# Rebalancing the per-block head masking between ScalarE, VectorE and GpSimd, and moving the group-end partial-sum additions to GpSimd

A Trainium2 kernel in raw Bass, reviewed for correctness before it was run.

## The reference

~~~python
import numpy as np
import jax
import jax.numpy as jnp
def _softmax(x, axis=-1):
    return jax.nn.softmax(x, axis=axis)
def _gelu(x):
    return jax.nn.gelu(x, approximate=True)
def _silu(x):
    return jax.nn.silu(x)
def _sigmoid(x):
    return jax.nn.sigmoid(x)
def _layernorm(x, axis=-1, eps=1e-05):
    m = jnp.mean(x, axis=axis, keepdims=True)
    v = jnp.var(x, axis=axis, keepdims=True)
    return (x - m) / jnp.sqrt(v + eps)
def _scatter_add(tgt, idx, src, axis=0):
    return tgt.at[idx].add(src)
def _segment_sum(src, seg, n):
    return jax.ops.segment_sum(src, seg, n)
kernel_name = 'mk_adj_resnorm_d1_adj_r2_20b569'
def setup_inputs(seed: int=0):
    np.random.seed(seed)
    _w = jnp.asarray
    def _rec_inputs():
        import jax
        import jax.numpy as jnp
        _gk = jax.random.key(seed)
        x = 0.0002141 + 1 * jax.random.normal(jax.random.fold_in(_gk, 1), (8192, 128), jnp.float32)
        _a = jax.random.bernoulli(jax.random.fold_in(_gk, 2), 0.000976562, (8192, 8192))
        _a = jnp.logical_or(_a, jnp.swapaxes(_a, -1, -2))
        _a = jnp.logical_or(_a, jnp.eye(8192, dtype=bool))
        adj = _a.astype(jnp.int32)
        return (x, adj)
    x, adj = _rec_inputs()
    def _L0_gnn_setup():
        import jax, jax.numpy as jnp
        import numpy as np
        N, IN_DIM, OUT_DIM, K = (3072, 128, 32, 4)
        NEG_SLOPE = 0.2
        key = jax.random.key(seed)
        k1, k2, k3, k4 = jax.random.split(key, 4)
        h = jax.random.normal(k1, (N, IN_DIM), dtype=jnp.float32)
        adj = jax.random.randint(k2, (N, N), 0, 2, dtype=jnp.int32)
        W = jax.random.normal(k3, (OUT_DIM * K, IN_DIM), dtype=jnp.float32) * (1.414 / np.sqrt(IN_DIM))
        a = jax.random.normal(k4, (K, 2 * OUT_DIM), dtype=jnp.float32) * (1.414 / np.sqrt(OUT_DIM))
        return {'h': h, 'adj': adj, 'W': W, 'a': a}
    _L0_gnn_all = _L0_gnn_setup()
    _L0_gnn_in = {k: v for k, v in _L0_gnn_all.items() if k in ('W', 'a')}
    del _L0_gnn_all
    return {'x': x, 'adj': adj, 'L0_gnn_W': _L0_gnn_in['W'], 'L0_gnn_a': _L0_gnn_in['a']}
def reference(x, adj, L0_gnn_W, L0_gnn_a):
    import jax
    import jax.numpy as jnp
    def _L0_gnn_ref(h, adj, W, a):
        import jax, jax.numpy as jnp
        import numpy as np
        N, IN_DIM, OUT_DIM, K = (3072, 128, 32, 4)
        NEG_SLOPE = 0.2
        n = h.shape[0]
        Wh = (h @ W.T).reshape(n, K, OUT_DIM).transpose(1, 0, 2)
        a1 = a[:, :OUT_DIM]
        a2 = a[:, OUT_DIM:]
        score_src = jnp.einsum('knd,kd->kn', Wh, a1)[:, :, None]
        score_dst = jnp.einsum('knd,kd->kn', Wh, a2)[:, None, :]
        e = jax.nn.leaky_relu(score_src + score_dst, NEG_SLOPE)
        e = jnp.where((adj == 0)[None, :, :], -jnp.inf, e)
        alpha = jax.nn.softmax(e, axis=-1)
        alpha = jnp.nan_to_num(alpha, nan=0.0)
        h_prime = jnp.einsum('kij,kjd->kid', alpha, Wh)
        return h_prime.transpose(1, 0, 2).reshape(n, K * OUT_DIM)
    x = _layernorm(x + _L0_gnn_ref(x, adj, L0_gnn_W, L0_gnn_a), axis=-1)
    return x
_drawn_inputs = setup_inputs
def setup_inputs(seed=0):
    import zlib
    import numpy as np
    out = dict(_drawn_inputs(seed))
    spreads = {}
    factors = {}
    for name, (base, spread) in spreads.items():
        noise = np.random.default_rng([zlib.crc32(name.encode()), seed]).standard_normal(out[name].shape)
        drawn = base * np.exp(spread * noise) if base else spread * noise
        out[name] = jnp.asarray(drawn.astype(out[name].dtype))
    for name, factor in factors.items():
        out[name] = (out[name] * factor).astype(out[name].dtype)
    return out
~~~

## The kernel before

This version passed the check below.

~~~python
from contextlib import ExitStack
import concourse.bass as bass
from concourse import mybir
def gat_layernorm(nc, x, adj, W, a, out):
    fp32, bf16, fp16, i32 = mybir.dt.float32, mybir.dt.bfloat16, mybir.dt.float16, mybir.dt.int32
    ALU = mybir.AluOpType
    ACT = mybir.ActivationFunctionType
    AX = mybir.AxisListType
    P = 128
    N, D_IN = x.shape
    HEADS, D_OUT = a.shape[0], a.shape[1] // 2
    D_ALL = HEADS * D_OUT
    SLOPE, EPS = 0.2, 1e-5
    STEEP = 2.0 ** 40
    EXPONENT_BITS = 0x7F800000
    TINY = 1e-37
    IB = 4
    ROWS = IB * P
    GROUPS = N // ROWS
    JB = N // P
    TJ = 4
    OCT = 8
    OCTS = JB // OCT
    XT = N // ROWS
    NB = 4
    NM = 2 * NB
    HC = D_OUT + 1
    BP, FP = 3, 2
    BC, FC = BP * HC, FP * HC
    CH = BC + FC
    CHUNKS = IB * HEADS
    PER_BANK = 512 // CH
    BANKS = -(-CHUNKS // PER_BANK)
    USED = PER_BANK * CH
    ACT_HEADS = 3
    POOL_HEAD = 0
    DVE_HEAD = 3
    PC = D_ALL + 2 * HEADS
    ctx = ExitStack()
    with ctx:
        def sb(name, shape, dt):
            return ctx.enter_context(nc.sbuf_tensor(name, shape, dt))
        def sem(name):
            return ctx.enter_context(nc.semaphore(name))
        G_words = sb("G", [P, JB, HEADS * BC], bf16)
        G = G_words[:, :, :].rearrange("p j (h s c) -> p j h s c", h=HEADS, s=BP)
        F = sb("F", [P, JB, HEADS, FP, HC], fp16)
        M = sb("M", [P, JB, HEADS, FP, HC], fp16)
        s_all = sb("s_all", [P, 2, HEADS, ROWS], fp32)
        adj_t = sb("adj_t", [P, 2, IB, OCT * P], bf16)
        mask = sb("mask", [P, NM, ROWS], bf16)
        step = sb("step", [P, NB, ACT_HEADS, ROWS], bf16)
        T = sb("T", [P, NB, HEADS, ROWS], bf16)
        xr = sb("xr", [P, 2, IB, D_IN], fp32)
        res, y = xr[:, 0], xr[:, 1]
        T_words = T[:, :, :, :].rearrange("p n h r -> p (n h r)").bitcast(fp32)
        w_sb, identf, proj = T_words[:, 0:D_IN], T_words[:, D_IN:D_IN + P], T_words[:, D_IN + P:D_IN + P + PC]
        a_blk = sb("a_blk", [P, 2 * HEADS], fp32)
        identb = sb("identb", [P, P], bf16)
        zeros = sb("zeros", [P, 2], bf16)
        d_act = sb("d_act", [P, OCT, ACT_HEADS], fp32)
        d_dve = sb("d_dve", [P, OCT], fp32)
        s_row = T_words[0:HEADS, 512:512 + 2 * ROWS].rearrange("p (n r) -> p n r", n=2)
        sd = sb("sd", [P, JB, 2 * HEADS], fp32)
        d_steep, d_neg = sd[:, :, 0:HEADS], sd[:, :, HEADS:2 * HEADS]
        Bv, Fv = (s_all[:, 1, h, 0:JB * HEADS].rearrange("p (j h) -> p j h", h=HEADS) for h in range(2))
        alpha = sb("alpha", [P, JB, HEADS], fp32)
        beta = sb("beta", [P, JB, HEADS], fp32)
        d_part = sb("d_part", [P, HEADS], fp32)
        d_max = sb("d_max", [P, HEADS], fp32)
        wh_part = sb("wh_part", [P, 2 * XT], fp32)
        wh_big = sb("wh_big", [P, 2], fp32)
        sigma = sb("sigma", [P, 2], fp32)
        late = sb("late", [P, CHUNKS * CH], fp32)
        wide = late[:, 0:2 * TJ * HEADS * 2 * HC].rearrange("p (n t h k c) -> p n t h k c", n=2, t=TJ, h=HEADS, k=2)
        xT = late[:, 0:2 * ROWS].rearrange("p (n r) -> p n r", n=2)
        acc_sb = late[:, :].rearrange("p (k c) -> p k c", c=CH)
        rden = sb("rden", [P, IB, HEADS], fp32)
        stats = sb("stats", [P, IB, 6], fp32)
        mv = sb("mv", [P, IB, 2], fp32)
        rstd = sb("rstd", [P, IB], fp32)
        eps_t = sb("eps_t", [P, 1], fp32)
        half_t = sb("half_t", [P, IB], fp32)
        Wh = G_words[:, :, :].bitcast(fp32)[:, :, 0:D_ALL]
        bank = [ctx.enter_context(nc.psum_tensor(f"bank{n}", [P, 512], fp32)) for n in range(8)]
        acc, tr, sp = bank[0:BANKS], bank[BANKS:8], bank[BANKS - 2:BANKS]
        trb = [t[:, :].bitcast(bf16) for t in tr]
        sT = nc.dram_tensor("sT_scratch", [HEADS, N], fp32, kind="Internal").ap()
        x_v = x.rearrange("(t b p) f -> t p b f", b=IB, p=P)
        o_v = out.rearrange("(t b p) f -> t p b f", b=IB, p=P)
        adj_v = adj.rearrange("(g b p) (c n) -> g c p b n", b=IB, p=P, n=OCT * P)
        sT_v = sT.rearrange("h (t n) -> t h n", n=ROWS)
        consts_set = sem("consts_set")
        w_loaded = sem("w_loaded")
        x_loaded = [sem(f"x_loaded{n}") for n in range(2)]
        xT_psum = sem("xT_psum")
        xT_copied = sem("xT_copied")
        wT_psum = sem("wT_psum")
        proj_set = sem("proj_set")
        wh_psum = sem("wh_psum")
        wh_copied = sem("wh_copied")
        s_copied = sem("s_copied")
        s_stored = sem("s_stored")
        s_loaded = [sem(f"s_loaded{n}") for n in range(2)]
        d_part_set = sem("d_part_set")
        d_max_set = sem("d_max_set")
        args_set = sem("args_set")
        exps_set = sem("exps_set")
        wide_set = sem("wide_set")
        part_set = sem("part_set")
        f_set = sem("f_set")
        m_set = sem("m_set")
        rest1_set = sem("rest1_set")
        rest2_set = sem("rest2_set")
        adj_loaded = [sem(f"adj_loaded{n}") for n in range(2)]
        transposed = sem("transposed")
        mask_set = sem("mask_set")
        step_pool_set = sem("step_pool_set")
        step_set = sem("step_set")
        d_act_set = sem("d_act_set")
        d_dve_set = sem("d_dve_set")
        T_dve = sem("T_dve")
        T_act = sem("T_act")
        T_pool = sem("T_pool")
        early_done = sem("early_done")
        block_done = sem("block_done")
        acc_done = sem("acc_done")
        acc_dve = sem("acc_dve")
        acc_act = sem("acc_act")
        res_loaded = sem("res_loaded")
        var_set = sem("var_set")
        rstd_set = sem("rstd_set")
        y_set = sem("y_set")
        stored = sem("stored")
        dve_chain = sem("dve_chain")
        def chunks_of(b):
            return min(PER_BANK, CHUNKS - b * PER_BANK)
        def counts(eng, q, n):
            return [q + k + 1 if isinstance(q, int) else eng.snap(q + k + 1) for k in range(n)]
        block = ctx.enter_context(nc.Block())
        LEAD = NB
        def done(n):
            return n + LEAD
        @block.sync
        def _(sync):
            sync.sem_inc(stored, 16 * LEAD)
            sync.sem_inc(s_stored, 16 * LEAD)
            sync.dma_start(w_sb, W[:, :]).then_inc(w_loaded, 16)
            sync.wait_ge(consts_set, 1)
            for h in range(HEADS):
                for side in range(2):
                    sync.dma_start(a_blk[h * D_OUT:(h + 1) * D_OUT, side * HEADS + h:side * HEADS + h + 1],
                                   a[h:h + 1, side * D_OUT:(side + 1) * D_OUT].rearrange("o n -> n o")
                                   ).then_inc(w_loaded, 16)
            def x_tile(t, n, waits):
                if waits:
                    sync.wait_ge(xT_psum, t - 1)
                sync.dma_start(xr[:, n], x_v[t]).then_inc(x_loaded[n], 16)
            def s_store(t, n):
                sync.wait_ge(s_copied, done(t + 1))
                sync.dma_start(sT_v[t], s_row[:, n]).then_inc(s_stored, 16)
            x_tile(0, 0, False)
            x_tile(1, 1, False)
            with sync.Fori(0, XT // 2 - 1) as u:
                t = 2 * u
                for n in range(2):
                    x_tile(t + n + 2, n, True)
                    s_store(t + n, n)
            for n in range(2):
                s_store(XT - 2 + n, n)
            sync.wait_ge(s_stored, 16 * done(XT))
            def load_s(g, n):
                src = sT_v[g].unsqueeze(0).to_broadcast([P, HEADS, ROWS])
                sync.dma_start(s_all[:, n], src).then_inc(s_loaded[n], 16)
            load_s(0, 0)
            def group(g, n, first=False, last=False):
                if not first:
                    sync.wait_ge(y_set, done(g))
                    sync.dma_start(o_v[g - 1], y).then_inc(stored, 16)
                else:
                    sync.wait_ge(part_set, done(3 * (JB // TJ)))
                if not last:
                    load_s(g + 1, 1 - n)
                sync.dma_start(res, x_v[g]).then_inc(res_loaded, 16)
            group(0, 0, first=True)
            with sync.Fori(0, GROUPS // 2 - 1) as u:
                g = 2 * u + 1
                group(g, 1)
                group(g + 1, 0)
            group(GROUPS - 1, 1, last=True)
            sync.wait_ge(y_set, done(GROUPS))
            sync.dma_start(o_v[GROUPS - 1], y).then_inc(stored, 16)
            sync.wait_ge(stored, 16 * done(GROUPS))
        @block.gpsimd
        def _(pool):
            pool.sem_inc(T_pool, LEAD)
            for n in range(2):
                nc.gpsimd.dma_start(adj_t[:, n], adj_v[0, n]).then_inc(adj_loaded[n], 16)
            nc.gpsimd.memset(a_blk[:, :], 0.0)
            nc.gpsimd.memset(zeros[:, :], 0.0)
            nc.gpsimd.memset(eps_t[:, :], EPS)
            nc.gpsimd.memset(half_t[:, :], -0.5)
            nc.gpsimd.memset(identb[:, :], 0.0)
            nc.gpsimd.memset(identf, 0.0).then_inc(consts_set, 1)
            pool.wait_ge(consts_set, 1)
            nc.gpsimd.affine_select(out=identb[:, :], in_=identb[:, :], compare_op=ALU.not_equal, fill=1.0,
                                    base=0, pattern=[[-1, P]], channel_multiplier=1).then_inc(consts_set, 1)
            nc.gpsimd.affine_select(out=identf, in_=identf, compare_op=ALU.not_equal, fill=1.0,
                                    base=0, pattern=[[-1, P]], channel_multiplier=1).then_inc(consts_set, 1)
            pool.wait_ge(d_part_set, 1)
            nc.gpsimd.partition_all_reduce(d_max[:, :], d_part[:, :], P, bass.bass_isa.ReduceOp.max).then_inc(d_max_set, 1)
            pool.wait_ge(d_part_set, 2)
            nc.gpsimd.partition_all_reduce(wh_big[:, 1:2], wh_big[:, 0:1], P, bass.bass_isa.ReduceOp.max).then_inc(d_max_set, 1)
            with pool.Fori(0, JB // TJ // 2) as u:
                m = 2 * u
                for n in range(2):
                    pool.wait_ge(part_set, done(3 * m + n + 3))
                    nc.gpsimd.tensor_tensor(wide[:, n, :, :, 0], wide[:, n, :, :, 0], G[:, bass.ds((m + n) * TJ, TJ), :, 1, :],
                                            ALU.subtract).then_inc(rest2_set, 1)
            def load_tile(g, c, t, n):
                pool.wait_ge(transposed, (t - 1) * OCT)
                nc.gpsimd.dma_start(adj_t[:, n], adj_v[g, c]).then_inc(adj_loaded[n], 16)
            def inverse_deviation(g):
                pool.wait_ge(var_set, g + 1)
                nc.gpsimd.tensor_tensor(rstd[:, :], mv[:, :, 1], half_t[:, :], ALU.pow).then_inc(rstd_set, 1)
            def octet(g, o, half, load=True, next_group=False, rstd_of=None):
                if load:
                    g_next, o_next = (g + 1, 0) if next_group else (g, o + 1)
                    load_tile(g_next, o_next, g * OCTS + o + 1, 1 - half)
                nth = counts(pool, g * JB + o * OCT, OCT)
                for k in range(OCT):
                    pool.wait_ge(mask_set, nth[k])
                    pool.wait_ge(early_done, nth[k])
                    pool.wait_ge(step_pool_set, nth[k])
                    nc.gpsimd.tensor_tensor(T[:, k % NB, POOL_HEAD], step[:, k % NB, POOL_HEAD], mask[:, k % NM],
                                            ALU.mult).then_inc(T_pool, 1)
                    if k == 1 and rstd_of is not None:
                        inverse_deviation(rstd_of)
            def group(g, first=False, last=False):
                octet(g, 0, 0, load=not first)
                octet(g, 1, 1, rstd_of=None if first else g - 1)
                with pool.Fori(1, OCTS // 2 - 1) as u:
                    for half in range(2):
                        octet(g, 2 * u + half, half)
                octet(g, OCTS - 2, 0)
                octet(g, OCTS - 1, 1, load=not last, next_group=True)
            group(0, first=True)
            with pool.Fori(1, GROUPS - 1) as g:
                group(g)
            group(GROUPS - 1, last=True)
            inverse_deviation(GROUPS - 1)
        @block.scalar
        def _(act):
            for ready in (step_set, part_set, xT_copied, s_copied, acc_act):
                act.sem_inc(ready, LEAD)
            act.wait_ge(wT_psum, 1)
            nc.scalar.copy(proj, sp[0][:, 0:PC]).then_inc(proj_set, 1)
            with act.Fori(0, XT // 2) as u:
                t = 2 * u
                for n in range(2):
                    act.wait_ge(xT_psum, t + n + 1)
                    if n == 0:
                        act.wait_ge(wh_psum, done(t))
                    nc.scalar.copy(xT[:, n], tr[n][:, :]).then_inc(xT_copied, 1)
                for n in range(2):
                    act.wait_ge(wh_psum, done(t + n + 1))
                    act.wait_ge(s_stored, 16 * done(t))
                    nc.scalar.copy(s_row[:, n], sp[n][0:HEADS, :]).then_inc(s_copied, 1)
            act.wait_ge(args_set, 1)
            nc.scalar.activation(Bv[:, :, :], Bv[:, :, :], ACT.Exp)
            nc.scalar.activation(Fv[:, :, :], Fv[:, :, :], ACT.Exp, scale=SLOPE)
            nc.scalar.activation(alpha[:, :, :], alpha[:, :, :], ACT.Exp)
            nc.scalar.activation(beta[:, :, :], beta[:, :, :], ACT.Exp).then_inc(exps_set, 1)
            with act.Fori(0, JB // TJ // 2) as u:
                m = 2 * u
                for part, ready in ((0, wide_set), (1, rest1_set), (2, rest2_set)):
                    for n in range(2):
                        act.wait_ge(ready, m + n + 1)
                        blk = bass.ds((m + n) * TJ, TJ)
                        last = nc.scalar.copy(G[:, blk, :, part, :], wide[:, n, :, :, 0])
                        if part == 0:
                            last = nc.scalar.activation(F[:, blk, :, 0, :], wide[:, n, :, :, 1], ACT.Copy,
                                                        scale=sigma[:, 0:1])
                        last.then_inc(part_set, 1)
            def octet(g, o, n, after_first=None):
                nth = counts(act, g * JB + o * OCT, OCT)
                act.wait_ge(step_set, nth[0] + (LEAD - 1))
                nc.scalar.copy(d_act[:, :, :], d_steep[:, bass.ds(o * OCT, OCT), 0:ACT_HEADS]).then_inc(d_act_set, 1)
                act.wait_ge(d_act_set, g * OCTS + o + 1)
                for k in range(OCT):
                    act.wait_ge(T_act, nth[k])
                    act.wait_ge(T_pool, nth[k])
                    for h in range(ACT_HEADS):
                        last = nc.scalar.activation(step[:, k % NB, h], s_all[:, n, h], ACT.Sigmoid, scale=STEEP,
                                                    bias=d_act[:, k, h:h + 1])
                        if h == POOL_HEAD:
                            last.then_inc(step_pool_set, 1)
                    last.then_inc(step_set, 1)
                    if k == 0 and after_first is not None:
                        take_sums(after_first)
            def take_sums(g):
                act.wait_ge(acc_done, g + 1)
                act.wait_ge(y_set, done(g))
                for b in range(BANKS // 2, BANKS):
                    n_ch = chunks_of(b)
                    nc.scalar.copy(late[:, b * USED:b * USED + n_ch * CH], acc[b][:, 0:n_ch * CH]).then_inc(acc_act, 1)
            def group(g, n, first=False):
                act.wait_ge(s_loaded[n], 8 * (g + 2 - n))
                octet(g, 0, n, None if first else g - 1)
                with act.Fori(1, OCTS) as o:
                    octet(g, o, n)
            group(0, 0, first=True)
            with act.Fori(0, GROUPS // 2 - 1) as u:
                g = 2 * u + 1
                group(g, 1)
                group(g + 1, 0)
            group(GROUPS - 1, 1)
            take_sums(GROUPS - 1)
        @block.vector
        def _(dve):
            links = [0]
            def link(ins):
                links[0] += 1
                ins.then_inc(dve_chain, 1)
                return links[0]
            for ready in (T_act, T_dve, wh_copied, acc_dve, y_set):
                dve.sem_inc(ready, LEAD)
            with dve.Fori(0, XT // 2) as u:
                t = 2 * u
                for n in range(2):
                    dve.wait_ge(wh_psum, done(t + n + 1))
                    for half in range(2):
                        src = acc[2 * n + half][:, 0:2 * PC].rearrange("p (b c) -> p b c", b=2)
                        blk = bass.ds((t + n) * IB + 2 * half, 2)
                        nc.vector.tensor_copy(Wh[:, blk, :], src[:, :, 0:D_ALL])
                        nc.vector.tensor_reduce(wh_part[:, bass.ds(2 * (t + n) + half, 1)], src[:, :, 0:D_ALL], AX.XY,
                                                ALU.max, apply_absolute_value=True)
                        nc.vector.tensor_copy(sd[:, blk, :], src[:, :, D_ALL:PC]).then_inc(wh_copied, 1)
            dve.wait_ge(wh_copied, done(2 * XT))
            s_c, d_c = sd[:, :, 0:HEADS], sd[:, :, HEADS:2 * HEADS]
            nc.vector.tensor_reduce(d_part[:, :], d_c.rearrange("p j h -> p h j"), AX.X, ALU.max).then_inc(d_part_set, 1)
            dve.wait_ge(dve_chain, link(nc.vector.tensor_reduce(wh_big[:, 0:1], wh_part[:, :], AX.X, ALU.max)))
            nc.vector.tensor_scalar(wh_big[:, 0:1], wh_big[:, 0:1], 1.0, None, ALU.max).then_inc(d_part_set, 1)
            dve.wait_ge(d_max_set, 1)
            D_b = d_max[:, :].unsqueeze(1).to_broadcast([P, JB, HEADS])
            nc.vector.tensor_tensor(Bv[:, :, :], d_c, D_b, ALU.subtract)
            nc.vector.tensor_tensor(Fv[:, :, :], d_c, D_b, ALU.subtract)
            dve.wait_ge(dve_chain, link(nc.vector.tensor_tensor(alpha[:, :, :], s_c, D_b, ALU.add)))
            dve.wait_ge(dve_chain, link(nc.vector.scalar_tensor_tensor(
                beta[:, :, :], alpha[:, :, :], SLOPE, alpha[:, :, :], ALU.mult, ALU.max)))
            zs = late[:, 0:JB * HEADS].rearrange("p (j h) -> p j h", h=HEADS)
            dve.wait_ge(dve_chain, link(nc.vector.tensor_tensor(zs, alpha[:, :, :], beta[:, :, :], ALU.subtract)))
            dve.wait_ge(dve_chain, link(nc.vector.scalar_tensor_tensor(
                beta[:, :, :], alpha[:, :, :], SLOPE, beta[:, :, :], ALU.mult, ALU.subtract)))
            dve.wait_ge(dve_chain, link(nc.vector.tensor_scalar(d_steep, d_neg, STEEP, None, ALU.mult)))
            nc.vector.tensor_scalar(d_neg, d_neg, -1.0, None, ALU.mult)
            nc.vector.tensor_copy(alpha[:, :, :], zs).then_inc(args_set, 1)
            dve.wait_ge(d_max_set, 2)
            dve.wait_ge(dve_chain, link(nc.vector.tensor_scalar(
                sigma[:, 0:1].bitcast(i32), wh_big[:, 1:2].bitcast(i32), EXPONENT_BITS, None, ALU.bitwise_and)))
            dve.wait_ge(dve_chain, link(nc.vector.tensor_scalar(sigma[:, 1:2], sigma[:, 0:1], 2.0 ** -14, None, ALU.mult)))
            dve.wait_ge(dve_chain, link(nc.vector.reciprocal(sigma[:, 0:1], sigma[:, 1:2])))
            dve.wait_ge(exps_set, 1)
            nc.vector.tensor_scalar(beta[:, :, :], beta[:, :, :], sigma[:, 1:2], -1.0, ALU.mult, ALU.mult)
            def weigh(m, n):
                blk = bass.ds((m + n) * TJ, TJ)
                wh = Wh[:, blk, :].rearrange("p j (h c) -> p j h c", h=HEADS)
                for k, v in enumerate((Bv, Fv)):
                    vb = v[:, blk, :]
                    nc.vector.tensor_copy(wide[:, n, :, :, k, D_OUT], vb)
                    last = nc.vector.tensor_tensor(wide[:, n, :, :, k, 0:D_OUT], wh,
                                                   vb.unsqueeze(3).to_broadcast([P, TJ, HEADS, D_OUT]), ALU.mult)
                last.then_inc(wide_set, 1)
            dve.wait_ge(args_set, 1)
            with dve.Fori(0, JB // TJ // 2) as u:
                m = 2 * u
                dve.wait_ge(part_set, done(3 * m))
                for n in range(2):
                    weigh(m, n)
                for n in range(2):
                    dve.wait_ge(part_set, done(3 * m + n + 1))
                    blk = bass.ds((m + n) * TJ, TJ)
                    for t in range(TJ):
                        last = nc.vector.scalar_tensor_tensor(
                            F[:, (m + n) * TJ + t, :, 1, :], wide[:, n, t, :, 1], sigma[:, 0:1],
                            F[:, (m + n) * TJ + t, :, 0, :], ALU.mult, ALU.subtract)
                    last.then_inc(f_set, 1)
                    nc.vector.tensor_tensor(wide[:, n, :, :, 0], wide[:, n, :, :, 0], G[:, blk, :, 0, :],
                                            ALU.subtract).then_inc(rest1_set, 1)
            dve.wait_ge(f_set, JB // TJ)
            nc.vector.tensor_scalar(M[:, :, :, :, :], F[:, :, :, :, :], -1.0, None, ALU.mult).then_inc(m_set, 1)
            def take_mask(k, nth):
                dve.wait_ge(transposed, nth)
                nc.vector.tensor_scalar(mask[:, k % NM], trb[k % 2][:, 0:ROWS], 0.0, None,
                                        ALU.not_equal).then_inc(mask_set, 1)
            def octet(g, o, n, ahead=True):
                nth = counts(dve, g * JB + o * OCT, OCT + 1)
                dve.wait_ge(T_dve, nth[0] + (LEAD - 1))
                nc.vector.tensor_copy(d_dve[:, :], d_neg[:, bass.ds(o * OCT, OCT), DVE_HEAD]).then_inc(d_dve_set, 1)
                dve.wait_ge(d_dve_set, g * OCTS + o + 1)
                for k in range(OCT):
                    b = k % NB
                    dve.wait_ge(mask_set, nth[k])
                    dve.wait_ge(early_done, nth[k])
                    nc.vector.scalar_tensor_tensor(T[:, b, DVE_HEAD], s_all[:, n, DVE_HEAD], d_dve[:, k:k + 1],
                                                   mask[:, k % NM], ALU.is_ge, ALU.mult).then_inc(T_dve, 1)
                    if k + 1 < OCT or ahead:
                        take_mask(k + 1, nth[k + 1])
                    dve.wait_ge(block_done, nth[k])
                    dve.wait_ge(step_set, nth[k] + LEAD)
                    nc.vector.tensor_tensor(T[:, b, POOL_HEAD + 1:ACT_HEADS], step[:, b, POOL_HEAD + 1:],
                                            mask[:, k % NM].unsqueeze(1).to_broadcast([P, ACT_HEADS - 1, ROWS]),
                                            ALU.mult).then_inc(T_act, 1)
                    yield
            def finish(g):
                got = [0]
                def wait_last(ins):
                    got[0] += 1
                    ins.then_inc(dve_chain, 1)
                    dve.wait_ge(dve_chain, CHAIN0 + g * CHAIN_STEP + got[0])
                rows = bass.ds(g * IB, IB)
                def per_row(v, width):
                    return v.rearrange("p b h -> p (b h)").unsqueeze(2).to_broadcast([P, CHUNKS, width])
                top, low = acc_sb[:, :, 0:HC], acc_sb[:, :, BC:BC + HC]
                dve.wait_ge(acc_act, done((g + 1) * (BANKS - BANKS // 2)))
                dve.wait_ge(acc_dve, done((g + 1) * (BANKS // 2)))
                nc.vector.tensor_tensor(low, low, acc_sb[:, :, BC + HC:CH], ALU.add)
                wait_last(nc.vector.tensor_tensor(top, top, acc_sb[:, :, HC:2 * HC], ALU.add))
                yield
                wait_last(nc.vector.tensor_tensor(top, top, acc_sb[:, :, 2 * HC:BC], ALU.add))
                yield
                nc.vector.tensor_tensor(low, low, per_row(beta[:, rows, :], HC), ALU.mult)
                wait_last(nc.vector.tensor_tensor(top, top, per_row(alpha[:, rows, :], HC), ALU.mult))
                yield
                wait_last(nc.vector.tensor_tensor(top, top, low, ALU.add))
                yield
                wait_last(nc.vector.tensor_scalar(rden[:, :, :], top[:, :, D_OUT].rearrange("p (b h) -> p b h", h=HEADS),
                                                  TINY, None, ALU.max))
                wait_last(nc.vector.reciprocal(rden[:, :, :], rden[:, :, :]))
                dve.wait_ge(stored, 16 * done(g))
                wait_last(nc.vector.tensor_tensor(y.rearrange("p b (h c) -> p (b h) c", h=HEADS), top[:, :, 0:D_OUT],
                                                  per_row(rden[:, :, :], D_OUT), ALU.mult))
                yield
                dve.wait_ge(res_loaded, 16 * g + 16)
                wait_last(nc.vector.tensor_tensor(y, y, res, ALU.add))
                yield
                for b in range(IB):
                    last = nc.vector.bn_stats(stats[:, b], y[:, b])
                wait_last(last)
                yield
                for b in range(IB):
                    last = nc.vector.bn_aggr(mv[:, b], stats[:, b])
                wait_last(last)
                nc.vector.tensor_scalar(mv[:, :, 1], mv[:, :, 1], EPS, None, ALU.add).then_inc(var_set, 1)
                yield
                yield
                dve.wait_ge(rstd_set, g + 1)
                for b in range(IB):
                    last = nc.vector.tensor_scalar(y[:, b], y[:, b], mv[:, b, 0:1], rstd[:, b:b + 1],
                                                   ALU.subtract, ALU.mult)
                last.then_inc(y_set, 1)
            CHAIN0, CHAIN_STEP = links[0], 10
            def take_sums(g):
                dve.wait_ge(acc_done, g + 1)
                for b in range(BANKS // 2):
                    nc.vector.tensor_copy(late[:, b * USED:(b + 1) * USED], acc[b][:, 0:USED]).then_inc(acc_dve, 1)
            def group(g, n, first=False, last=False):
                dve.wait_ge(s_loaded[n], 8 * (g + 2 - n))
                steps = octet(g, 0, n)
                next(steps)
                if first:
                    for _ in steps:
                        pass
                else:
                    take_sums(g - 1)
                    closing = finish(g - 1)
                    for steps in (steps, octet(g, 1, n)):
                        for _ in steps:
                            next(closing, None)
                    for _ in closing:
                        pass
                with dve.Fori(1 if first else 2, OCTS - last) as o:
                    for _ in octet(g, o, n):
                        pass
                if last:
                    for _ in octet(g, OCTS - 1, n, ahead=False):
                        pass
            take_mask(0, 1)
            group(0, 0, first=True)
            with dve.Fori(0, GROUPS // 2 - 1) as u:
                g = 2 * u + 1
                group(g, 1)
                group(g + 1, 0)
            group(GROUPS - 1, 1, last=True)
            take_sums(GROUPS - 1)
            for _ in finish(GROUPS - 1):
                pass
        @block.tensor
        def _(pe):
            for ready in (early_done, block_done, wh_psum):
                pe.sem_inc(ready, LEAD)
            pe.wait_ge(consts_set, 3)
            pe.wait_ge(w_loaded, 16 * (1 + 2 * HEADS))
            nc.tensor.transpose(sp[0][:, 0:P], w_sb, identf)
            nc.tensor.matmul(sp[0][:, P:PC], w_sb, a_blk[:, :], start=True, stop=True).then_inc(wT_psum, 1)
            pe.wait_ge(proj_set, 1)
            with pe.Fori(0, XT // 2) as u:
                t = 2 * u
                for n in range(2):
                    pe.wait_ge(x_loaded[n], 8 * t + 16)
                    pe.wait_ge(xT_copied, done(t))
                    for b in range(IB):
                        last = nc.tensor.transpose(tr[n][:, b * P:(b + 1) * P], xr[:, n, b], identf)
                    last.then_inc(xT_psum, 1)
                for n in range(2):
                    pe.wait_ge(xT_copied, done(t + n + 1))
                    if n == 0:
                        pe.wait_ge(wh_copied, done(2 * t))
                        pe.wait_ge(s_copied, done(t))
                    for b in range(IB):
                        nc.tensor.matmul(acc[2 * n + b // 2][:, (b % 2) * PC:(b % 2 + 1) * PC],
                                         xT[:, n, b * P:(b + 1) * P], proj, start=True, stop=True)
                    nc.tensor.matmul(sp[n][0:HEADS, :], proj[:, D_ALL:D_ALL + HEADS], xT[:, n],
                                     start=True, stop=True).then_inc(wh_psum, 1)
            def transpose_block(pair, half, k, nth=None):
                b = k % 2
                pair, half = (pair + 1, 0) if half and k >= OCT else (pair, half + k // OCT)
                if k % OCT == 0:
                    pe.wait_ge(adj_loaded[half], 16 * pair + 16)
                if nth is not None:
                    pe.wait_ge(mask_set, nth[k - 2])
                for r in range(IB):
                    last = nc.tensor.transpose(trb[b][:, r * P:(r + 1) * P],
                                               adj_t[:, half, r, k % OCT * P:(k % OCT + 1) * P], identb[:, :])
                last.then_inc(transposed, 1)
            G_flat = G_words[:, :, :].rearrange("p j c -> p (j c)")
            F_flat = F[:, :, :, :, :].rearrange("p j h s c -> p (j h s c)")
            M_flat = M[:, :, :, :, :].rearrange("p j h s c -> p (j h s c)")
            def chunk(r, h):
                n = r * HEADS + h
                return acc[n // PER_BANK], n % PER_BANK * CH
            def add_block(g_at, f_at, k, nth):
                b = k % NB
                def add(lhsT, flat, start, width, dst):
                    return nc.tensor.matmul(dst, lhsT, flat[:, bass.ds(start, width)], start=False, stop=False,
                                            skip_group_check=True)
                pe.wait_ge(mask_set, nth[k])
                for r in range(IB):
                    h = 0
                    while h < HEADS:
                        bank_h, col = chunk(r, h)
                        n = min(HEADS - h, PER_BANK - col // CH)
                        dst = bank_h[:, col:col + n * CH].rearrange("p (n c) -> p n c", c=CH)[:, :, BC:CH]
                        add(mask[:, k % NM, r * P:(r + 1) * P], M_flat, f_at + (k * HEADS + h) * FC, n * FC, dst)
                        h += n
                for heads, ready, free in (([DVE_HEAD], T_dve, None), ([POOL_HEAD], T_pool, early_done),
                                           (range(POOL_HEAD + 1, ACT_HEADS), T_act, block_done)):
                    pe.wait_ge(ready, nth[k] + LEAD)
                    for h in heads:
                        for flat, at, width, first in ((G_flat, g_at, BC, 0), (F_flat, f_at, FC, BC)):
                            for r in range(IB):
                                bank_h, col = chunk(r, h)
                                last = add(T[:, b, h, r * P:(r + 1) * P], flat, at + (k * HEADS + h) * width, width,
                                           bank_h[:, col + first:col + first + width])
                    if free is not None:
                        last.then_inc(free, 1)
            def octet(g, u, half, ahead=True):
                o, pair = 2 * u + half, g * (OCTS // 2) + u
                nth = counts(pe, g * JB + o * OCT, OCT)
                g_at, f_at = o * (OCT * HEADS * BC), o * (OCT * HEADS * FC)
                if not isinstance(o, int):
                    g_at, f_at = pe.snap(g_at), pe.snap(f_at)
                for k in range(OCT):
                    if k + 2 < OCT or ahead:
                        transpose_block(pair, half, k + 2, nth)
                    add_block(g_at, f_at, k, nth)
            def open_sums(g):
                pe.wait_ge(acc_dve, done(g * (BANKS // 2)))
                pe.wait_ge(acc_act, done(g * (BANKS - BANKS // 2)))
                for b in range(BANKS):
                    nc.tensor.matmul(acc[b][:, USED:USED + 2], identb[:, :], zeros[:, :], start=True, stop=False,
                                     skip_group_check=True)
            def close_sums():
                for b in range(BANKS):
                    last = nc.tensor.matmul(acc[b][:, USED:USED + 2], identb[:, :], zeros[:, :], start=False, stop=True,
                                            skip_group_check=True)
                last.then_inc(acc_done, 1)
            pe.wait_ge(m_set, 1)
            pe.wait_ge(part_set, done(3 * (JB // TJ)))
            pe.wait_ge(s_copied, done(XT))
            for k in range(2):
                transpose_block(0, 0, k)
            with pe.Fori(0, GROUPS - 1) as g:
                open_sums(g)
                with pe.Fori(0, OCTS // 2) as u:
                    for half in range(2):
                        octet(g, u, half)
                close_sums()
            open_sums(GROUPS - 1)
            with pe.Fori(0, OCTS // 2 - 1) as u:
                for half in range(2):
                    octet(GROUPS - 1, u, half)
            for half in range(2):
                octet(GROUPS - 1, OCTS // 2 - 1, half, ahead=half == 0)
            close_sums()
_INS = ["x", "adj", "L0_gnn_W", "L0_gnn_a"]
def kernel(**inputs):
    import numpy as np
    import concourse.bacc as bacc
    from concourse.bass_utils import run_bass_kernel_spmd
    nc = bacc.Bacc("TRN2", target_bir_lowering=False, num_devices=1)
    arrays, args = {}, []
    for name in _INS:
        v = np.ascontiguousarray(inputs[name])
        arrays[f"in_{name}"] = v
        args.append(nc.dram_tensor(f"in_{name}", v.shape, mybir.dt.from_np(v.dtype), kind="ExternalInput").ap())
    shape = inputs["x"].shape
    args.append(nc.dram_tensor("out", shape, mybir.dt.float32, kind="ExternalOutput").ap())
    gat_layernorm(nc, *args)
    r = run_bass_kernel_spmd(nc, [arrays], core_ids=[0])
    return r.results[0]["out"]
~~~

## The change

In two of every eight blocks (`LIGHT = (2, 6)`), ScalarE computes only two step functions. GpSimd then masks heads 0 and 1, and VectorE makes heads 2 and 3 directly with a compare-and-multiply. The three additions that join the high and low parts of the accumulated sums move from VectorE's `finish` to a GpSimd routine, `add_parts`, signalled through `top_set` and `sums_set`. The aim is to even out the load of the three elementwise engines without changing the arithmetic.

~~~diff
--- before.py
+++ after.py
@@ -30,12 +30,13 @@
     CH = BC + FC
     CHUNKS = IB * HEADS
     PER_BANK = 512 // CH
     BANKS = -(-CHUNKS // PER_BANK)
+    DVE_BANKS = BANKS // 2
+    ACT_BANKS = BANKS - DVE_BANKS
     USED = PER_BANK * CH
     ACT_HEADS = 3
-    POOL_HEAD = 0
-    DVE_HEAD = 3
+    LIGHT = (2, 6)
     PC = D_ALL + 2 * HEADS
     ctx = ExitStack()
     with ctx:
         def sb(name, shape, dt):
@@ -58,9 +59,9 @@
         a_blk = sb("a_blk", [P, 2 * HEADS], fp32)
         identb = sb("identb", [P, P], bf16)
         zeros = sb("zeros", [P, 2], bf16)
         d_act = sb("d_act", [P, OCT, ACT_HEADS], fp32)
-        d_dve = sb("d_dve", [P, OCT], fp32)
+        d_dve = sb("d_dve", [P, OCT, 2], fp32)
         s_row = T_words[0:HEADS, 512:512 + 2 * ROWS].rearrange("p (n r) -> p n r", n=2)
         sd = sb("sd", [P, JB, 2 * HEADS], fp32)
         d_steep, d_neg = sd[:, :, 0:HEADS], sd[:, :, HEADS:2 * HEADS]
         Bv, Fv = (s_all[:, 1, h, 0:JB * HEADS].rearrange("p (j h) -> p j h", h=HEADS) for h in range(2))
@@ -127,8 +128,10 @@
         acc_done = sem("acc_done")
         acc_dve = sem("acc_dve")
         acc_act = sem("acc_act")
         res_loaded = sem("res_loaded")
+        top_set = sem("top_set")
+        sums_set = sem("sums_set")
         var_set = sem("var_set")
         rstd_set = sem("rstd_set")
         y_set = sem("y_set")
         stored = sem("stored")
@@ -222,23 +225,34 @@
                 nc.gpsimd.dma_start(adj_t[:, n], adj_v[g, c]).then_inc(adj_loaded[n], 16)
             def inverse_deviation(g):
                 pool.wait_ge(var_set, g + 1)
                 nc.gpsimd.tensor_tensor(rstd[:, :], mv[:, :, 1], half_t[:, :], ALU.pow).then_inc(rstd_set, 1)
-            def octet(g, o, half, load=True, next_group=False, rstd_of=None):
+            def add_parts(g):
+                top, low = acc_sb[:, :, 0:HC], acc_sb[:, :, BC:BC + HC]
+                pool.wait_ge(acc_act, done((g + 1) * ACT_BANKS))
+                pool.wait_ge(acc_dve, done((g + 1) * DVE_BANKS))
+                nc.gpsimd.tensor_tensor(top, top, acc_sb[:, :, HC:2 * HC], ALU.add).then_inc(top_set, 1)
+                nc.gpsimd.tensor_tensor(low, low, acc_sb[:, :, BC + HC:CH], ALU.add)
+                pool.wait_ge(top_set, g + 1)
+                nc.gpsimd.tensor_tensor(top, top, acc_sb[:, :, 2 * HC:BC], ALU.add).then_inc(sums_set, 1)
+            def octet(g, o, half, load=True, next_group=False, sums_of=None, rstd_of=None):
                 if load:
                     g_next, o_next = (g + 1, 0) if next_group else (g, o + 1)
                     load_tile(g_next, o_next, g * OCTS + o + 1, 1 - half)
                 nth = counts(pool, g * JB + o * OCT, OCT)
                 for k in range(OCT):
                     pool.wait_ge(mask_set, nth[k])
-                    pool.wait_ge(early_done, nth[k])
+                    pool.wait_ge(block_done if k in LIGHT else early_done, nth[k])
                     pool.wait_ge(step_pool_set, nth[k])
-                    nc.gpsimd.tensor_tensor(T[:, k % NB, POOL_HEAD], step[:, k % NB, POOL_HEAD], mask[:, k % NM],
-                                            ALU.mult).then_inc(T_pool, 1)
-                    if k == 1 and rstd_of is not None:
+                    for h in range(2 if k in LIGHT else 1):
+                        last = nc.gpsimd.tensor_tensor(T[:, k % NB, h], step[:, k % NB, h], mask[:, k % NM], ALU.mult)
+                    last.then_inc(T_pool, 1)
+                    if k == 3 and sums_of is not None:
+                        add_parts(sums_of)
+                    if k == 3 and rstd_of is not None:
                         inverse_deviation(rstd_of)
             def group(g, first=False, last=False):
-                octet(g, 0, 0, load=not first)
+                octet(g, 0, 0, load=not first, sums_of=None if first else g - 1)
                 octet(g, 1, 1, rstd_of=None if first else g - 1)
                 with pool.Fori(1, OCTS // 2 - 1) as u:
                     for half in range(2):
                         octet(g, 2 * u + half, half)
@@ -247,8 +261,9 @@
             group(0, first=True)
             with pool.Fori(1, GROUPS - 1) as g:
                 group(g)
             group(GROUPS - 1, last=True)
+            add_parts(GROUPS - 1)
             inverse_deviation(GROUPS - 1)
         @block.scalar
         def _(act):
             for ready in (step_set, part_set, xT_copied, s_copied, acc_act):
@@ -289,20 +304,22 @@
                 act.wait_ge(d_act_set, g * OCTS + o + 1)
                 for k in range(OCT):
                     act.wait_ge(T_act, nth[k])
                     act.wait_ge(T_pool, nth[k])
-                    for h in range(ACT_HEADS):
+                    heads = ACT_HEADS - (k in LIGHT)
+                    for h in range(heads):
                         last = nc.scalar.activation(step[:, k % NB, h], s_all[:, n, h], ACT.Sigmoid, scale=STEEP,
                                                     bias=d_act[:, k, h:h + 1])
-                        if h == POOL_HEAD:
+                        if h == (k in LIGHT):
                             last.then_inc(step_pool_set, 1)
-                    last.then_inc(step_set, 1)
+                        elif h == (0 if k in LIGHT else heads - 1):
+                            last.then_inc(step_set, 1)
                     if k == 0 and after_first is not None:
                         take_sums(after_first)
             def take_sums(g):
                 act.wait_ge(acc_done, g + 1)
                 act.wait_ge(y_set, done(g))
-                for b in range(BANKS // 2, BANKS):
+                for b in range(DVE_BANKS, BANKS):
                     n_ch = chunks_of(b)
                     nc.scalar.copy(late[:, b * USED:b * USED + n_ch * CH], acc[b][:, 0:n_ch * CH]).then_inc(acc_act, 1)
             def group(g, n, first=False):
                 act.wait_ge(s_loaded[n], 8 * (g + 2 - n))
@@ -395,23 +412,28 @@
                                         ALU.not_equal).then_inc(mask_set, 1)
             def octet(g, o, n, ahead=True):
                 nth = counts(dve, g * JB + o * OCT, OCT + 1)
                 dve.wait_ge(T_dve, nth[0] + (LEAD - 1))
-                nc.vector.tensor_copy(d_dve[:, :], d_neg[:, bass.ds(o * OCT, OCT), DVE_HEAD]).then_inc(d_dve_set, 1)
+                nc.vector.tensor_copy(d_dve[:, :, :], d_neg[:, bass.ds(o * OCT, OCT), 2:HEADS]).then_inc(d_dve_set, 1)
                 dve.wait_ge(d_dve_set, g * OCTS + o + 1)
                 for k in range(OCT):
                     b = k % NB
                     dve.wait_ge(mask_set, nth[k])
                     dve.wait_ge(early_done, nth[k])
-                    nc.vector.scalar_tensor_tensor(T[:, b, DVE_HEAD], s_all[:, n, DVE_HEAD], d_dve[:, k:k + 1],
-                                                   mask[:, k % NM], ALU.is_ge, ALU.mult).then_inc(T_dve, 1)
+                    def whole(h):
+                        return nc.vector.scalar_tensor_tensor(T[:, b, h], s_all[:, n, h], d_dve[:, k, h - 2:h - 1],
+                                                              mask[:, k % NM], ALU.is_ge, ALU.mult)
+                    whole(3).then_inc(T_dve, 1)
                     if k + 1 < OCT or ahead:
                         take_mask(k + 1, nth[k + 1])
                     dve.wait_ge(block_done, nth[k])
-                    dve.wait_ge(step_set, nth[k] + LEAD)
-                    nc.vector.tensor_tensor(T[:, b, POOL_HEAD + 1:ACT_HEADS], step[:, b, POOL_HEAD + 1:],
-                                            mask[:, k % NM].unsqueeze(1).to_broadcast([P, ACT_HEADS - 1, ROWS]),
-                                            ALU.mult).then_inc(T_act, 1)
+                    if k in LIGHT:
+                        whole(2).then_inc(T_act, 1)
+                    else:
+                        dve.wait_ge(step_set, nth[k] + LEAD)
+                        nc.vector.tensor_tensor(T[:, b, 1:ACT_HEADS], step[:, b, 1:ACT_HEADS],
+                                                mask[:, k % NM].unsqueeze(1).to_broadcast([P, ACT_HEADS - 1, ROWS]),
+                                                ALU.mult).then_inc(T_act, 1)
                     yield
             def finish(g):
                 got = [0]
                 def wait_last(ins):
@@ -421,15 +443,11 @@
                 rows = bass.ds(g * IB, IB)
                 def per_row(v, width):
                     return v.rearrange("p b h -> p (b h)").unsqueeze(2).to_broadcast([P, CHUNKS, width])
                 top, low = acc_sb[:, :, 0:HC], acc_sb[:, :, BC:BC + HC]
-                dve.wait_ge(acc_act, done((g + 1) * (BANKS - BANKS // 2)))
-                dve.wait_ge(acc_dve, done((g + 1) * (BANKS // 2)))
-                nc.vector.tensor_tensor(low, low, acc_sb[:, :, BC + HC:CH], ALU.add)
-                wait_last(nc.vector.tensor_tensor(top, top, acc_sb[:, :, HC:2 * HC], ALU.add))
-                yield
-                wait_last(nc.vector.tensor_tensor(top, top, acc_sb[:, :, 2 * HC:BC], ALU.add))
-                yield
+                for _ in range(3):
+                    yield
+                dve.wait_ge(sums_set, g + 1)
                 nc.vector.tensor_tensor(low, low, per_row(beta[:, rows, :], HC), ALU.mult)
                 wait_last(nc.vector.tensor_tensor(top, top, per_row(alpha[:, rows, :], HC), ALU.mult))
                 yield
                 wait_last(nc.vector.tensor_tensor(top, top, low, ALU.add))
@@ -458,12 +476,12 @@
                 for b in range(IB):
                     last = nc.vector.tensor_scalar(y[:, b], y[:, b], mv[:, b, 0:1], rstd[:, b:b + 1],
                                                    ALU.subtract, ALU.mult)
                 last.then_inc(y_set, 1)
-            CHAIN0, CHAIN_STEP = links[0], 10
+            CHAIN0, CHAIN_STEP = links[0], 8
             def take_sums(g):
                 dve.wait_ge(acc_done, g + 1)
-                for b in range(BANKS // 2):
+                for b in range(DVE_BANKS):
                     nc.vector.tensor_copy(late[:, b * USED:(b + 1) * USED], acc[b][:, 0:USED]).then_inc(acc_dve, 1)
             def group(g, n, first=False, last=False):
                 dve.wait_ge(s_loaded[n], 8 * (g + 2 - n))
                 steps = octet(g, 0, n)
@@ -552,10 +570,11 @@
                         n = min(HEADS - h, PER_BANK - col // CH)
                         dst = bank_h[:, col:col + n * CH].rearrange("p (n c) -> p n c", c=CH)[:, :, BC:CH]
                         add(mask[:, k % NM, r * P:(r + 1) * P], M_flat, f_at + (k * HEADS + h) * FC, n * FC, dst)
                         h += n
-                for heads, ready, free in (([DVE_HEAD], T_dve, None), ([POOL_HEAD], T_pool, early_done),
-                                           (range(POOL_HEAD + 1, ACT_HEADS), T_act, block_done)):
+                for heads, ready, free in (([3], T_dve, None),
+                                           ([0, 1] if k in LIGHT else [0], T_pool, early_done),
+                                           ([2] if k in LIGHT else [1, 2], T_act, block_done)):
                     pe.wait_ge(ready, nth[k] + LEAD)
                     for h in heads:
                         for flat, at, width, first in ((G_flat, g_at, BC, 0), (F_flat, f_at, FC, BC)):
                             for r in range(IB):
@@ -574,10 +593,10 @@
                     if k + 2 < OCT or ahead:
                         transpose_block(pair, half, k + 2, nth)
                     add_block(g_at, f_at, k, nth)
             def open_sums(g):
-                pe.wait_ge(acc_dve, done(g * (BANKS // 2)))
-                pe.wait_ge(acc_act, done(g * (BANKS - BANKS // 2)))
+                pe.wait_ge(acc_dve, done(g * DVE_BANKS))
+                pe.wait_ge(acc_act, done(g * ACT_BANKS))
                 for b in range(BANKS):
                     nc.tensor.matmul(acc[b][:, USED:USED + 2], identb[:, :], zeros[:, :], start=True, stop=False,
                                      skip_group_check=True)
             def close_sums():
~~~

## The check

The check is the build for the chip, then a run in the instruction-level simulator with its race detector on. The run must end, and the outputs must be finite and agree with the reference within bounds. The ways it can end:

A. it passes
B. a data race: two accesses to the same memory (SBUF, PSUM or DRAM) that nothing orders, a PSUM bank conflict among them
C. a semaphore race: a wait that different increments can meet, or an increment or clear that is not ordered with a wait and can change what the wait sees
D. deadlock or hang: instructions wait on each other for ever, whether the build finds the cycle, the simulator stops, or the run times out
E. NaN or inf turns up in an output or on the way
F. wrong values: finite, but they differ from the reference by more than the check allows
G. a read of memory that was never written or still holds another tile's data, or an access out of bounds
H. the build refuses the kernel: no space, an operand or instruction that the hardware rules do not allow, or a check of the builder such as low-precision accumulation
I. the chip stops the program with an error

## The review, before the run

The sizes are GROUPS=16, JB=64, OCT=8, NB=4, NM=8, BANKS=6, `DVE_BANKS`=`ACT_BANKS`=3 and LEAD=4.

**Slot reuse in `T` and `step`.** Block i uses slot k % 4, and both light values, 2 and 6, give slot 2. A light block therefore always follows a light block in its slot, so writer and reader roles never mix.
- GpSimd writes `T[:, 2, 0:2]` after `block_done` reaches `nth[k]`, which with LEAD means block i-4 is fully consumed. This is stricter than needed.
- VectorE writes head 2 after `dve.wait_ge(block_done, nth[k])` and head 3 after `early_done`. PE reads head 3 before it raises `early_done`.
- `step[:, 2, 2]` is never written and never read.
- The setup aliases in `T_words` end at word 1536. Slot 2 starts at word 2048, so the new writers meet no alias.

**Counts per block.** Every semaphore still rises once per block.
- ScalarE, light: h=0 raises `step_set` and h=1 raises `step_pool_set`, so the latter covers both steps. Otherwise h=0 raises `step_pool_set` and h=2 raises `step_set`.
- GpSimd raises `T_pool` on the last of its one or two multiplies.
- VectorE raises `T_act` in either branch.
- PE's head lists, `[0, 1]` then `[2]`, match the producers.

**Completion order within an engine.** One increment on the last GpSimd instruction covers the earlier ones. The passing version already relied on this: only the `identf` memset signals for `a_blk`, `zeros` and `identb`.

**`d_dve` and `d_act`.** Each octet overwrites `d_dve` after `T_dve` shows block 7's head 3 done. The last `whole(2)` is at k=6, earlier on the same engine, so it is covered. Block 7 is not light, so its `step_set` comes from the last activation and covers all `d_act` reads. The slice `d_dve[:, k, h - 2:h - 1]` is [P, 1] and picks the right head from `2:HEADS`.

**Mask reuse.** `take_mask(k + 1)` overwrites block i-7's slot. VectorE has already waited for `early_done` of block i-4. That follows `T_pool` of i-4 and `T_act` of i-5, so all old readers are finished.

**`late`.** This is the largest move.
- `add_parts(g)` waits for `acc_act` and `acc_dve` at 3(g+1)+4, which matches three copies per side per group plus LEAD.
- The second addition into `top` waits on `top_set`. The `low` addition precedes the instruction that raises `sums_set`.
- VectorE waits for `sums_set` g+1 before reading.
- The next overwrite by VectorE follows `finish`. ScalarE's follows `y_set` done(g). Both therefore follow `add_parts`.
- Increments of `sums_set`: 15 inside the groups and one at the end, making 16. The last wait is 16.

**`dve_chain`.** `finish` now has eight `wait_last` calls: alpha product, sum, max, reciprocal, y product, residual, `bn_stats` and `bn_aggr`. `CHAIN_STEP` is 8.

**Deadlock.** This is the place that deserves the least trust.
- `finish(g-1)` first waits on `sums_set` after VectorE's block 4. GpSimd reaches `add_parts` after its block 3. That needs mask 3, taken in VectorE's block 2, step 3, and PE completions from the previous group.
- Mask 2 needs PE past `open_sums`. That needs the two `take_sums`, and each runs after its engine's block 0. No cycle appears.
- Counting yields, `var_set` rises after block 1 of octet 1, and `rstd_set` is awaited after block 3. GpSimd's inverse deviation follows its block 3 there, which needs nothing VectorE does after that wait.
- The tail calls `add_parts(15)` before `inverse_deviation(15)`, matching `finish(15)`.

**`s_all` reload.** `y_set` still follows VectorE's `step_set` wait at k=7, so ScalarE's reads of the old half are complete.

**Space and legality.** SBUF comes to about 207.5 kB per partition, against about 213 kB usable. `d_dve` adds 32 bytes. GpSimd touches only SBUF. The PSUM traffic is unchanged.

**Numerics.** `is_ge` against -d gives the same step as the steep sigmoid except at a tie, where leaky ReLU's two branches agree. The additions keep their order.

Chances: A 92%, B 3%, C 1%, D 1.5%, E 0.3%, F 1%, G 0.5%, H 0.6%, I 0.1%.

Forecast: A.

## The result

The version passed the check.

## Why

The pass shows that orders, counts and values held in the simulator. The slips below are worked out from the code and were not run.

**Roles that change by block.** Block i uses slot k % 4 of `T` and `step`. `LIGHT = (2, 6)` puts every light block in slot 2, so once the block loop runs, the same engine always writes the same head in each slot.
- GpSimd waits with `pool.wait_ge(block_done if k in LIGHT else early_done, nth[k])`. For this `LIGHT`, `early_done` would also be enough, because PE reads heads 0 and 1 of a light block before raising it.
- With `(2, 5)`, slot 1 would alternate between roles, and the stricter wait would carry the order for head 1.

**One increment per block.** `step_set` still rises in light blocks, at h = 0, though VectorE skips its wait there. ScalarE needs that rise itself, through `act.wait_ge(step_set, nth[0] + (LEAD - 1))`.
- In the second octet that value is 9 + 3 = 12, which is LEAD plus eight blocks.
- Without the rise in blocks 2 and 6 the count would stop at 10, and ScalarE would wait on itself for ever.

`step_pool_set` rises at h = 1 in light blocks, so it covers both steps that GpSimd reads. Raised at h = 0, it would leave the second read unordered.

**`d_act`.** The copy that overwrites it relies on the same wait. Block 7 is not light, so its `step_set` comes from the last activation. With 7 in `LIGHT`, the h = 1 read of `d_act` would fall after the increment.

**`late`.** `add_parts` waits for `acc_act` and `acc_dve` at 3(g + 1) + 4, which is three copies a side per group plus LEAD.
- The two additions into `top` are separated by `pool.wait_ge(top_set, g + 1)`.
- The `low` addition has no increment of its own. It stands before the instruction that raises `sums_set`, on the same engine.
- The passing version already let one GpSimd increment stand for earlier instructions, as the `identf` memset does for `a_blk`.
- VectorE reads after `dve.wait_ge(sums_set, g + 1)`. The next group's copies into `late` come after `finish`.

**Order between VectorE and GpSimd.** The three bare yields put VectorE's `sums_set` wait after its block 4. GpSimd reaches `add_parts` after its block 3, which needs mask 3, and VectorE takes mask 3 in its block 2.
- With no yields, VectorE would wait after block 1, having taken masks no further than mask 2.
- GpSimd would then stand earlier in its code, at the `mask_set` wait for block 3, and each would hold up the other.
- For the masks, one yield is already enough.

**Hand-kept counts.** `finish` lost two `wait_last` calls, and `CHAIN_STEP` went from 10 to 8. Left at 10, the second `finish` would make its first `dve_chain` wait for CHAIN0 + 11 when only CHAIN0 + 9 can arrive. The tail call `add_parts(GROUPS - 1)` supplies the sixteenth `sums_set`, without which the last `finish` would hang.

**Values.** Testing s against −d gives the same step as the steep sigmoid away from a tie. Each sum adds its parts in the same order as before. The pass bounds the error but does not say how large it is.

The evidence does not settle whether the new split is faster, nor which waits could be dropped.

## On a chip

The `low` addition and the first multiply of each light block carry no increment, so on a chip they rest on GpSimd finishing its instructions in order. The Trainium skill (GPSIMD Engine Reference) says each core starts its next instruction when its share of the last is done, and here every core reads only its own partitions, which supports this; no chip run is shown. Speed is also open: the Trainium skill (SBUF — State Buffer) says a VectorE instruction with two SBUF inputs contends with a GpSimd one that reads SBUF, and the change gives GpSimd more such work.

## The review in hindsight

The forecast was right. Two steps decided it. The first was noticing that both light values give slot 2, which removes most of the reuse questions. The second was placing the yields against block numbers: "`finish(g-1)` first waits on `sums_set` after VectorE's block 4. GpSimd reaches `add_parts` after its block 3", together with the fact that mask 3 comes from VectorE's block 2.

It also recounted the eight `wait_last` calls against `CHAIN_STEP`, and saw that block 7 is not light, which keeps the `d_act` overwrite ordered.

No real flaw was found. It could have stated the margin: for the masks, one of the three yields is enough, and leaving out all three would deadlock.

## What to carry to other kernels

When work moves between engines only in some iterations, check which buffer slots those iterations use, and that every semaphore still rises once per iteration even where a consumer no longer waits on it. When a step moves out of a hand-counted chain, recount the chain constant and the tail calls. When one engine now waits for another in mid-stream, write down what the second needs from the first before it gets there, and compare that with where the wait stands.
